# A change to a kernel

A Trainium2 kernel in Tile. Each change is traced through the code before it is run; then its result is given, and at the end why.

## The inputs

The reference program's inputs, by name, type and shape:

~~~text
x: float32 [2708, 512]
adj: float32 [2708, 2708]
L0_gnn_W: float32 [4, 128, 128]
L0_gnn_V: float32 [4, 2, 128, 1]
L0_gnn_enc_bn_gamma: float32 [512]
L0_gnn_enc_bn_beta: float32 [512]
L0_gnn_enc_mlp_W: float32 [512, 512]
L0_gnn_enc_mlp_b: float32 [512]
L0_gnn_enc_mlp_bn_gamma: float32 [512]
L0_gnn_enc_mlp_bn_beta: float32 [512]
L0_gnn_dec_mlp_W: float32 [512, 512]
L0_gnn_dec_mlp_b: float32 [512]
L0_gnn_dec_mlp_bn_gamma: float32 [512]
L0_gnn_dec_mlp_bn_beta: float32 [512]
L1_gnn_W: float32 [512, 512]
L1_gnn_b: float32 [512]
L2_gnn_weight: float32 [512, 512]
L2_gnn_bias: float32 [512]
L2_gnn_node_w: float32 [512, 1]
L2_gnn_edge_w: float32 [512, 512]
L3_gnn_Wq: float32 [512, 512]
L3_gnn_bq: float32 [512]
L3_gnn_Wk: float32 [512, 512]
L3_gnn_bk: float32 [512]
L3_gnn_Wv: float32 [512, 512]
L3_gnn_bv: float32 [512]
~~~

## The kernel

This version passes the check below. Parts that the changes do not touch are left out, as marked.

~~~python
from contextlib import ExitStack, nullcontext
import concourse.bass as bass
import concourse.tile as tile
from concourse import bass_isa, mybir
from concourse._compat import with_exitstack
from concourse.masks import make_identity
F32 = mybir.dt.float32
F32R = mybir.dt.float32r
BF16 = mybir.dt.bfloat16
U8 = mybir.dt.uint8
AF = mybir.ActivationFunctionType
ALU = mybir.AluOpType
AX = mybir.AxisListType
PSUM = bass.MemoryType.PSUM
P = 128
# ... lines 16 to 47 left out
):
    nc = tc.nc
    N, F = x.shape
    H = w0.shape[1]
    C = F // P
    NT = (N + P - 1) // P
    NFULL = N // P
    BLOCKS = [(i * P, min(P, N - i * P)) for i in range(NT)]
    BANK = 512
    Q = 32
    REST = N - NFULL * P
# ... lines 59 to 61 left out
    small = ctx.enter_context(tc.tile_pool(name="small", bufs=4))
# ... lines 63 to 95 left out
        st = small.tile([P, 6], F32, tag="ln_st", name="ln_st")
# ... lines 97 to 108 left out
    NHALF, HB, HP = 2, 3, 2
# ... lines 110 to 117 left out
    DR = P + 1
    PER = BANK // DR
# ... lines 120 to 123 left out
    TURNS = (NB + QUAD - 1) // QUAD
# ... lines 125 to 131 left out
    dram = ctx.enter_context(tc.tile_pool(name="dram", bufs=1, space=bass.MemoryType.DRAM))
# ... lines 133 to 139 left out
    pf = feats.enter_context(tc.tile_pool(name="feat", bufs=1, side="right"))
    with ExitStack() as l0:
        p0 = l0.enter_context(tc.tile_pool(name="l0", bufs=1))
# ... lines 143 to 168 left out
        def project(att, psum):
# ... lines 170 to 248 left out
            def rest(step):
                with tc.issue_after(step.ins):
                    for jt in range(AT_ONCE, NT):
                        values_of(jt)
                    for ci in range(HB, NCH):
                        c0, w = CHUNKS[ci]
                        f1c = att.tile([P, BW], F32, tag="rs", name="f1c")
                        f1_rows(ci, f1c)
                        nc.gpsimd.dma_start(f1_d[:, c0 : c0 + w], f1c[0 : 32 * H : 32, :w])
                    copies(xw[:, NT - 1].rearrange("p h e -> p (h e)"))
                    copies(f2h[:, NT - 1, :])
                    nc.vector.tensor_scalar(bm1, prm_sb[:, MB_DEC, :], 1.0, None, ALU.subtract)
# ... lines 261 to 271 left out
        def attention_pass(values, first, att, psum, finish, f1b=None, blocks=(), spread=None, rest=None):
# ... lines 273 to 288 left out
            def form(hf, p, jt, att, prepare, f1b, tv):
                h0, w = HSPAN[hf]
                j0, n = BLOCKS[jt]
                src = adjT if prepare else adj_d
# ... lines 293 to 321 left out
                for k in range(HP):
                    h = HP * p + k
                    with tc.issue_after(turn.ins) if turn else nullcontext():
                        tanh = nc.scalar.activation(
# ... lines 326 to 328 left out
                            bias=f2h[:n, jt, h : h + 1],
                            scale=0.5,
                        )
                ab = a[:n, :w].unsqueeze(1).to_broadcast([n, HP, w])
                step = nc.vector.scalar_tensor_tensor(tv, tv, GUARD, ab, ALU.add, ALU.mult)
                exp = nc.scalar.activation(tv, tv, AF.Exp, scale=0.5)
# ... lines 335 to 378 left out
                    psum.tile([P, HP, BANK], F32, tag=f"po{q}", name="po", bufs=1)
# ... lines 380 to 384 left out
                    psum.tile([P, BANK], F32, tag=f"psm{k}", name="po", bufs=1)
# ... lines 386 to 388 left out
            later = []
            loads = []
            opening = {}
            po = None
            turns, waiting, held = [], [], []
            parts = [(hf, p) for hf in range(NHALF) for p in range(H // HP)]
            steps = [(part, place) for part in parts for place in range(NT)]
            front = 2 if first else 0
            last_step, rb = None, None
            for k in range(len(steps) + front):
                if k < len(steps):
# ... lines 400 to 431 left out
                    kept = kept_d.get((hf, p, jt))
                    if kept is None or first:
                        rows = n if n == P else HR
                        last_step = form(hf, p, jt, att, prepare, f1b, t[:rows, :, :w])
                        if rest is not None:
                            rest(last_step)
                            rest = None
# ... lines 439 to 450 left out
                if po is None:
                    po = banks()
# ... lines 453 to 460 left out
                waiting.append(lambda a=(1, part, place, t): node_sums(*a))
# ... lines 462 to 475 left out
        def elu(pool, ps, w, bias=None, less=-1.0, dst=None, last=False):
# ... lines 477 to 486 left out
            dst = r if dst is None else dst
# ... lines 488 to 491 left out
        def batch_scale(stats, gamma, name, more=0):
# ... lines 493 to 496 left out
            scale = pf.tile([P, C], F32, name=f"{name}_scale")
            inv_std(scale, mv[:, :, 1], BN_EPS)
            nc.vector.tensor_tensor(scale, scale, prm_sb[:, gamma, :], ALU.mult)
            return scale, mv[:, :, 0]
        ready = [None]
        def batch_shift(scale, mean, beta, name):
            shift = pf.tile([P, C], F32, name=f"{name}_shift")
            nc.vector.tensor_tensor(shift, mean, scale, ALU.mult)
            ready[0] = nc.vector.tensor_tensor(shift, prm_sb[:, beta, :], shift, ALU.subtract)
            return shift
        def small_product(ps, w, v, row):
            for c in range(C):
                nc.tensor.matmul(
                    ps[:1, :F], v[:, c : c + 1], w[:, c, :], start=(c == 0), stop=(c == C - 1)
                )
            nc.vector.tensor_copy(row, ps[:1, :F])
# ... lines 513 to 522 left out
        bias = p0.tile([P, 2, C], F32, name="enc_bias")
        with (
            tc.tile_pool(name="att_a", bufs=2) as att,
            tc.tile_pool(name="ps_a", bufs=1, space=PSUM) as psum,
        ):
            f1b, blocks, spread, rest = project(att, psum)
            mlp_w = []
            ft = feat_tile("ft")
            def keep(hf, p, po, later):
                h0, w = HSPAN[hf]
                if hf == 0 and p == 0:
                    mlp_w.append(load_mlp(enc_wT, "enc_w"))
                kept = []
                all_rows = wide_tile(att, "rows").rearrange("p (k r d) -> p k r d", k=HP, d=P)
                for k in range(HP):
# ... lines 538 to 545 left out
                    for b, g in groups:
                        m = NODES[hf][g[0]][1]
                        src = po[k][b][:m, g[0] % PER * DR : (g[-1] % PER + 1) * DR]
                        src = src.rearrange("p (r e) -> p r e", e=DR)
                        own = rc[:m, g[0] : g[-1] + 1]
                        nc.vector.tensor_scalar(own, src[:, :, P], TINY, None, ALU.max)
                        nc.vector.reciprocal(own, own)
                        nc.vector.tensor_tensor(
                            rows[:m, g[0] : g[-1] + 1, :],
                            src[:, :, :P],
                            own.unsqueeze(2).to_broadcast([m, len(g), P]),
                            ALU.mult,
                        )
                    kept.append((rows, rc))
                def turn(k):
                    h = HP * p + k
                    rows, rc = kept[k]
                    for b in range(TURNS):
                        slots = range(b * QUAD, min(NB, (b + 1) * QUAD))
                        bank = po[1][(TURNS * k + b) % (HB + 1)]
# ... lines 566 to 586 left out
                        dst = ft[:, h, h0 + c0 : h0 + c0 + cw]
                        nc.vector.tensor_copy(dst, bank[:, :cw])
                        later.append(
                            lambda dst=dst, n=TURNS * hf + b: nc.vector.bn_stats(
                                stats[:, h, n, :], dst
# ... lines 592 to 594 left out
            attention_pass(xw, True, att, psum, keep, f1b, blocks, spread, rest)
# ... lines 596 to 602 left out
            for name, w in (("wq", wq), ("wk", wk)):
                for part in range(2):
                    tag = "z" if len(raws) == 3 else "a"
                    t = att.tile([P, HW], F32, tag=tag, name=name, bufs=1 if tag == "z" else 4)
                    t = t[:, : half * F].rearrange("p (c o) -> p c o", c=half)
# ... lines 608 to 613 left out
                    raws.append(t)
            for k, wt in enumerate((wqT, wkT)):
# ... lines 616 to 626 left out
        with (
            tc.tile_pool(name="att_c", bufs=1) as att,
            tc.tile_pool(name="ps_c", bufs=1, space=PSUM) as psum,
        ):
            mqk = emb[:, NT - 3 * C : NT - 2 * C, :]
            def merged(c):
                ps = psum.tile([P, F], F32, tag="misc", name="ps_m", bufs=2)
# ... lines 634 to 641 left out
                nc.scalar.activation(mqk[:, c, :], ps, AF.Copy, scale=qscale)
# ... lines 643 to 645 left out
            pm = small_product(
                psum.tile([P, F], F32, tag="misc", name="ps_shift", bufs=2),
# ... lines 648 to 651 left out
            nc.vector.tensor_tensor(bias[:, 0, :], pm, prm_sb[:, MB_ENC, :], ALU.add)
            nc.vector.tensor_scalar(bias[:, 1, :], bias[:, 0, :], 1.0, None, ALU.subtract)
            for c in range(C):
                if c % 2:
                    nc.scalar.activation(
                        enc_w[:, c, :], enc_w[:, c, :], AF.Copy, scale=scale1[:, c : c + 1]
                    )
                else:
                    nc.vector.tensor_scalar(
                        enc_w[:, c, :], enc_w[:, c, :], scale1[:, c : c + 1], None, ALU.mult
# ... lines 662 to 671 left out
            pu = small_product(
                psum.tile([P, F], F32, tag="misc", name="ps_u", bufs=2),
# ... lines 674 to 677 left out
            nc.scalar.activation(uq, pu, AF.Copy, scale=qscale)
            turned = 0
            for ci, (c0, w) in enumerate(CHUNKS):
                pss = []
                for o in range(C):
                    if o % HP == 0:
                        slot = (C * ci + o) // HP % HB
                        pair = psum.tile([P, HP, BANK], F32, tag=f"po{slot}", name="ps_mlp")
# ... lines 686 to 694 left out
                    pss.append(ps)
                for o in range(C):
                    dst = ft[:, o, c0 : c0 + w]
                    r = elu(
                        att, pss[o][:, :w], w, bias[:, 0, o : o + 1], bias[:, 1, o : o + 1]
                    )
                    nc.vector.scalar_tensor_tensor(
                        dst, dst, scale1[:, o : o + 1], r, ALU.mult, ALU.add
                    )
                    nc.vector.bn_stats(stats[:, o, ci, :], dst)
                while turned < NT and sum(BLOCKS[turned]) <= c0 + w:
                    j0, n = BLOCKS[turned]
# ... lines 707 to 709 left out
                    nc.scalar.copy(emb[:n, turned, :], tp[:n].rearrange("p c d -> p (c d)"))
                    turned += 1
# ... lines 712 to 720 left out
            def centre(pm):
# ... lines 722 to 734 left out
                for c in range(C):
                    nc.vector.scalar_tensor_tensor(
                        w1_held[:, c, :], pm, -1.0 / F, w1_held[:, c, :], ALU.mult, ALU.add
# ... lines 738 to 740 left out
            early = [ci for ci, (c0, w) in enumerate(PIECES) if C * (c0 + w) <= (NT - C) * F]
# ... lines 742 to 746 left out
            def decode(hf, p, po, rb):
# ... lines 748 to 756 left out
                last = p + 1 == H // HP
                final = last and hf == NHALF - 1
                def take(k, q):
                    h = HP * p + k
                    q0, qw = HCH[hf][q]
                    nc.vector.scalar_tensor_tensor(
                        t[:, h, q0 : q0 + qw],
                        po[HB * k + q][:, :qw],
                        scale2[:, h : h + 1],
                        rb[:, k, q0 : q0 + qw],
                        ALU.mult,
                        ALU.mult,
                    )
                def shifted(k, q):
# ... lines 771 to 773 left out
                    nc.vector.scalar_tensor_tensor(
                        y, y, shift2[:, h : h + 1], linked[:, q0 : q0 + qw], ALU.add, ALU.mult
                    )
                def turn(k, q):
# ... lines 778 to 780 left out
                    ps = po[HB * k + q]
# ... lines 782 to 784 left out
                    elu(att, ps[:, :qw], qw, dst=y)
                def mlp(q, o, st, wide, part=None):
                    q0, qw = HCH[hf][q]
                    nth = HB * hf + q
                    if part is not None:
                        q0, qw, nth = q0 + part * (qw // 2), qw // 2, nth + part
                    done = part in (None, 1)
# ... lines 792 to 806 left out
                    r = elu(
# ... lines 808 to 812 left out
                        dst=r,
                        last=final and q + 1 == HB and o + 1 == C and done,
                    )
                    st.setdefault("sums", []).append((t[:, o, q0 : q0 + qw], r, o, nth))
                    def add(dst, y, r, o, nth):
                        nc.vector.tensor_tensor(dst, y, r, ALU.add)
                        nc.vector.bn_stats(stats[:, o, nth, :], dst)
                    if not done:
                        y, r, o, nth = st["sums"].pop()
# ... lines 822 to 834 left out
                if not final:
# ... lines 836 to 838 left out
                    rest = [lambda k=k, q=q: after(k, q) for k in range(HP) for q in range(HB)]
                    for q in range(HB if last else 0):
                        st = {}
                        wide = q + 1 == HB
                        dest = spare if wide else rest
# ... lines 844 to 846 left out
                    return rest
# ... lines 848 to 862 left out
                for q in range(HB):
# ... lines 864 to 871 left out
                    if q == 0:
                        centre(po[0])
# ... lines 874 to 878 left out
                rest = [
# ... lines 880 to 884 left out
                wk_again = rest[0][:, : C * F].rearrange("p (c o) -> p c o", c=C)
                wq_again = rest[1][:, : C * P].rearrange("p (c o) -> p c o", c=C)
                mqk = rest[1][:, C * P : C * P + F]
                w1_sb = pf.tile([P, C, F], F32, tag="mlp_w", name="w1_sb")
                with tc.issue_after(last_dec[0].ins):
# ... lines 890 to 893 left out
                with tc.issue_after(last_dec[0].ins):
                    for o in range(C):
                        nc.tensor.matmul(
                            po[1],
# ... lines 898 to 902 left out
                nc.scalar.activation(mqk, po[1], AF.Copy, scale=qscale)
# ... lines 904 to 910 left out
        nc.vector.tensor_scalar(dsum, dsum, -1.0, float(N), ALU.mult, ALU.add)
# ... lines 912 to 915 left out
    with (
        tc.tile_pool(name="l1", bufs=1) as p1,
        tc.tile_pool(name="l1ps", bufs=2, space=PSUM) as psum,
        ExitStack() as main,
    ):
        hid_hi = p1.tile([P, NT, F], F32R, name="hid_hi")
        hid_lo = p1.tile([P, NT, F], F32R, name="hid_lo")
        nc.gpsimd.memset(hid_hi[:, NT - 1, :].bitcast(F32), 0.0)
        work = main.enter_context(tc.tile_pool(name="l1w", bufs=2))
        with tc.tile_pool(name="l1a", bufs=1) as pre:
# ... lines 926 to 928 left out
            turned = 0
            for ci, (c0, w) in enumerate(PIECES):
                for c in range(C):
                    cols = ot[:, c, c0 : c0 + w]
                    nc.scalar.activation(
                        cols,
                        cols,
                        AF.Identity,
                        bias=shift3[:, c : c + 1],
                        scale=scale3[:, c : c + 1],
                    )
                    nc.vector.tensor_tensor(cols, cols, x_held[ci][:, c, :], ALU.add)
                while turned < NT and sum(BLOCKS[turned]) <= c0 + w:
                    it = turned
                    i0, n = BLOCKS[it]
# ... lines 944 to 946 left out
                    ps = psum.tile([P, F], F32, tag="po1", name="ps_hid")
# ... lines 948 to 951 left out
                    nc.vector.tensor_scalar(less[:n], mean, rstd, -1.0, ALU.mult, ALU.mult)
                    nc.scalar.activation(xs[:n, it, :], rows, AF.Identity, bias=less[:n], scale=rstd)
                    full = pre.tile([P, F], F32, tag="full", name="full")
                    nc.vector.scalar_tensor_tensor(
                        full[:n], ps[:n], rstd, b1_sb[:n], ALU.mult, ALU.add
                    )
                    nc.scalar.copy(hid_hi[:n, it, :], full[:n])
                    nc.vector.tensor_tensor(
# ... lines 960 to 962 left out
                        ALU.subtract,
                    )
                    turned += 1
            nc.gpsimd.dma_start(hid_hi[Q : Q + REST, NT - 1, :], hid_lo[:REST, NT - 1, :])
        feats.close()
        l2_weights = ExitStack()
        pw2 = l2_weights.enter_context(tc.tile_pool(name="l2wt", bufs=1, side="right"))
        G = 4
        later = []
        for g in range(0, NT, G):
# ... lines 973 to 980 left out
            pos = {
                it: psum.tile([P, F], F32, tag=f"po{it - g}", name="ps_nb", bufs=1 + (it - g < 2))
                for it in group
            }
            for jt, (j0, m) in enumerate(BLOCKS):
                if later and jt % 4 == 3:
                    y, n = later.pop(0)
                    layer_norm(y, y, n)
                raw = work.tile([P, G * P], F32, tag="raw", name="raw", bufs=5)
                a = work.tile([P, G * P], F32R, tag="at", name="at", bufs=3)
# ... lines 991 to 994 left out
                with tc.issue_after(ready[0].ins) if g == 0 and jt < 5 else nullcontext():
# ... lines 996 to 999 left out
                for it in group:
                    n = BLOCKS[it][1]
                    at = a[:, (it - g) * P : (it - g) * P + n]
                    for k, half in enumerate(halves):
# ... lines 1004 to 1010 left out
            for it in group:
                n = BLOCKS[it][1]
                y = xs[:n, it, :]
                nc.vector.scalar_tensor_tensor(
                    y, pos[it][:n], rdeg[:n, it : it + 1], y, ALU.mult, ALU.add
                )
                later.append((y, n))
        last_rows = later
    featp = ctx.enter_context(tc.tile_pool(name="featp", bufs=1))
    GROUP = 2
    HF = F // 2
    assert NT % GROUP == 0 and NFULL == NT - 1 and HF == 2 * P
    GROUPS = [[g, g + 1] for g in range(0, NT, GROUP)]
    NG = len(GROUPS)
    REMNANT = NG - 1
    GSPAN = [(g[0] * P, sum(BLOCKS[it][1] for it in g)) for g in GROUPS]
    GW = GROUP * P
    x2_d = dram.tile([N, F], F32, name="x2_d")
    x3_d = dram.tile([N, F], F32, name="x3_d")
    v3_d = dram.tile([N, F], F32, name="v3_d")
# ... lines 1031 to 1034 left out
    def transpose_rows(psum, dst, rows, n, copy):
        tp = psum.tile([P, C, P], F32, tag="tp", name="tp")
        for c in range(C):
            nc.tensor.transpose(tp[:, c, :n], rows[:n, c * P : (c + 1) * P], ident[:n, :n])
        copy(dst, tp[:, :, :n])
    def project_wide(psum, w, xt, width, put):
        for o in range(C):
            ps = psum.tile([P, BANK], F32, tag="tp", name="ps_wide")
# ... lines 1043 to 1051 left out
    def softmax_layer(
        att, psum, later, keys, vals, query, score, weigh, load_rest, finish, mirror, tile_a, lag
    ):
        full, S, apart, vals4, po = vals
        def key_order(gi):
            half = NG // 2 + 1
            late = list(range(half)) + [REMNANT] + list(range(half, REMNANT))
            if not mirror:
                return late if gi else list(range(NG))
            early = [g for g in late if g < gi]
            late = [g for g in late if g >= gi]
            place = {g: (k + 0.5) / len(early) for k, g in enumerate(early)}
            place |= {g: (k + 0.5) / len(late) for k, g in enumerate(late)}
            order = sorted(place, key=place.get)
            assert order[0] != REMNANT
            return order
        kept = {
            (g, gi): dram.tile([GSPAN[gi][1], GW], F32, name=f"scores_{g}_{gi}")
            for gi in range(NG if mirror else 0)
            for g in range(gi)
        }
        def rows_of(g, dst, src):
            if g != REMNANT:
                return [(dst, src.rearrange("(b p) i -> p b i", p=P))]
            return [(dst[:, 0, :], src[:P]), (dst[:REST, 1, :], src[P:])]
        def load_a(a, gi, g):
            c0, w = GSPAN[gi]
            j0, m = GSPAN[g]
            src = adjT[j0 : j0 + m, c0 : c0 + w]
            if g != REMNANT:
                nc.sync.dma_start(a[:, :, :w], src.rearrange("(b p) i -> p b i", p=P))
                return a
            nc.vector.memset(a[:, 1, :], 0.0)
            nc.sync.dma_start(a[:, 0, :w], src[:P])
            for r in range(0, P, Q):
                nc.sync.dma_start(a[r : r + REST, 1, :w], src[P:])
            return a
        def turned(gi, g):
            return mirror and g < gi
        def fetch(t):
            gi, k = divmod(t, NG)
            if k == 0:
                states[gi] = {
                    "gi": gi, "e": [], "a": [], "wa": {}, "t": {}, "mx": {}, "count": [0, 0],
                    "order": key_order(gi),
# ... lines 1097 to 1104 stand in the diff
                load_a(a, gi, g)
                return
            i0, w = GSPAN[gi]
# ... lines 1108 to 1115 stand in the diff
            states[gi]["wa"][k] = load_a(a, gi, states[gi]["order"][k])
        def by_rows(g, *tiles):
            if g != REMNANT:
                return [tiles]
            return [[t[:, 0] for t in tiles], [t[:REST, 1] for t in tiles]]
        def running_max(st, k, kind):
            gi, g, e = st["gi"], st["order"][k], st["e"][k]
            w = GW if kind == "rows" else GSPAN[gi][1]
            part = gi if kind == "rows" else g
            seen = st["mx"].setdefault(kind, [])
            if not seen:
                seen.append(e)
                return
            if len(seen) == 1:
                seen.append(tile_mx(kind))
                src = seen[0]
                if kind == "columns" and g == REMNANT:
                    nc.vector.tensor_copy(seen[1][:, 1, :w], src[:, 1, :w])
            else:
                src = seen[1]
            for d, x, y in by_rows(part, seen[1], src, e):
                nc.vector.tensor_tensor(d[..., :w], x[..., :w], y[..., :w], ALU.max)
        def tile_mx(kind):
            if kind == "rows":
                return tile_a("mx")
            return att.tile([P, GROUP, GW], F32, tag="mx", name="mx", bufs=1)
# ... lines 1142 to 1148 stand in the diff
            c0, w = GSPAN[gi]
            e = st["e"][k]
            ps = psum.tile([P, GROUP, GW], F32, tag="ps_s", name="ps_s")
            own = mirror and g == gi and g != REMNANT
            def block(jb, i):
                j = BLOCKS[GROUPS[g][jb]][0]
                for c in range(C):
                    nc.tensor.matmul(
                        ps[:, jb, i:w],
# ... lines 1158 to 1166 left out
            if own:
                held = att.tile([P, GROUP, GW], F32, tag="x", name="s_own", bufs=4)
                nc.scalar.copy(held[:, 0, :P], ps[:, 0, P:])
            elif g == REMNANT:
                j = BLOCKS[NT - 1][0]
                parts = psum.tile([P, BANK], F32, tag="tp", name="ps_parts")
                for c in range(C):
                    nc.tensor.matmul(
                        parts[c * Q : (c + 1) * Q, :w],
# ... lines 1176 to 1180 left out
                nc.scalar.copy(e[:, 1, :w], parts[:, :w])
            else:
                block(1, 0)
            def rest():
                if own:
                    nc.tensor.transpose(ps[:, 1, :P], held[:, 0, :P], ident)
                elif g == REMNANT:
                    nc.tensor.matmul(
                        ps[:, 1, :w], quarters, e[:, 1, :w], start=True, stop=True
                    )
                if mirror and g > gi:
                    s = att.tile([P, GROUP, GW], F32, tag="x", name="s_raw", bufs=4)
# ... lines 1193 to 1199 stand in the diff
            rest()
        def largest(st):
            gi = st["gi"]
            w = GSPAN[gi][1]
            columns = st["mx"]["columns"]
            if len(columns) == 2:
                mx = columns[1]
                nc.vector.tensor_tensor(mx[:, 0, :w], mx[:, 0, :w], mx[:, 1, :w], ALU.max)
            else:
                e, mx = columns[0], tile_mx("columns")
                nc.vector.tensor_copy(mx[:, 0, :w], e[:, 0, :w])
                nc.vector.tensor_tensor(
                    mx[:REST, 0, :w], mx[:REST, 0, :w], e[:REST, 1, :w], ALU.max
                )
            tp = psum.tile([P, C, P], F32, tag="tp", name="tp_mx")
            nm = small.tile([P, GROUP], F32, tag="nm", name="nm")
            sizes = [BLOCKS[it][1] for it in GROUPS[gi]]
            runs = [(0, GROUP, P)] if gi != REMNANT else [(b, 1, n) for b, n in enumerate(sizes)]
            rows = st["mx"].get("rows")
            if rows:
                nr = small.tile([P, GROUP], F32, tag="nr", name="nr")
# ... lines 1221 to 1225 left out
            for b, n in enumerate(sizes):
# ... lines 1227 to 1235 left out
        def spread(st):
            gi, nm = st["gi"], st["nm"]
            w = GSPAN[gi][1]
            pb = psum.tile([P, BANK], F32, tag="tp", name="pb")
            for b, it in enumerate(GROUPS[gi]):
                n = BLOCKS[it][1]
# ... lines 1242 to 1245 left out
                    start=True,
                    stop=True,
                )
            st["nmax"] = att.tile([P, GW], F32, tag="nmax", name="nmax", bufs=1)
            nc.scalar.copy(st["nmax"][:, :w], pb[:, :w])
        def begin_exp(st, k):
            gi, g = st["gi"], st["order"][k]
            w = GSPAN[gi][1]
            if not turned(gi, g):
# ... lines 1255 to 1262 stand in the diff
                st["sums"] = small.tile([P, GROUP, NG], F32, tag="sums", name="sums", bufs=2)
# ... lines 1264 to 1273 stand in the diff
            e = st["e"][k]
            if turned(gi, g):
                ps = psum.tile([P, GROUP, GW], F32, tag="ps_s", name="ps_e")
                for jb in range(GROUP):
                    for b, it in enumerate(GROUPS[gi]):
                        n = BLOCKS[it][1]
                        nc.tensor.transpose(
                            ps[:, jb, b * P : b * P + n],
# ... lines 1282 to 1317 stand in the diff
            acc = st["acc"]
            nc.vector.tensor_tensor(acc[:, 0, :w], acc[:, 0, :w], acc[:, 1, :w], ALU.add)
            m = st["count"][0]
            pr = psum.tile([P, BANK], F32, tag="tp", name="pr")
            rs = small.tile([P, GROUP], F32, tag="rs", name="rs")
            for b, it in enumerate(GROUPS[gi]):
                n = BLOCKS[it][1]
                own = rs[:n, b : b + 1]
                nc.tensor.matmul(
                    pr[:n, b : b + 1],
                    acc[:, 0, b * P : b * P + n],
# ... lines 1329 to 1338 left out
            st["rs"] = rs
        def one_sum(st, k):
            gi, g = st["gi"], st["order"][k]
            w = GSPAN[gi][1]
            e = st["e"][k]
            last = k == NG - 1
            def product(bank, half, lhsT, rhs, rows=slice(0, P), first=None):
                nc.tensor.matmul(
                    po[bank][rows, half, :],
                    lhsT,
                    rhs,
                    start=(k == 0 and half == 0) if first is None else first,
                    stop=last,
                    skip_group_check=True,
                )
            if gi == REMNANT:
                i = [slice(0, P), slice(w - Q, w)]
                if g != REMNANT:
                    d = st["t"].pop(k).rearrange("p q i -> p (q i)")
                    v0, v1 = full[:, GROUP * g, :], full[:, GROUP * g + 1, :]
# ... lines 1359 to 1364 left out
                    for n, (half, x, v) in enumerate(terms):
                        product(0, half, x[:, i[0]], v, first=(k == 0 and n == 0))
                    for n, (half, x, v) in enumerate(terms):
# ... lines 1368 to 1370 left out
                else:
                    for jb, n in ((0, P), (1, REST)):
# ... lines 1373 to 1385 left out
            i1, i2 = slice(0, P), slice(P, GW)
            if g == REMNANT:
# ... lines 1388 to 1392 left out
                for n, (bank, half, i) in enumerate(((0, 1, i1), (2, 1, i2), (1, 1, i1), (3, 0, i2))):
                    own = slice(n * Q, n * Q + REST)
                    product(bank, half, e[own, 1, i], vals4[own])
                return
            t = st["t"].pop(k)
            v0, v1 = full[:, GROUP * g, :], full[:, GROUP * g + 1, :]
# ... lines 1399 to 1405 left out
        def end(st):
            gi, rs, r = st["gi"], st["rs"], st["r"]
            c = att.tile([P, GROUP, F], F32, tag="c", name="c", bufs=1)
            if gi == REMNANT:
                nc.scalar.copy(c[:, 1, :HF], po[1][:, 0, :])
                picked = psum.tile([P, BANK], F32, tag="tp", name="ps_po4")
                for n in range(C):
                    own = slice((n + 1) * Q - REST, (n + 1) * Q)
                    nc.tensor.matmul(
                        picked[:REST, n // 2 * HF : (n // 2 + 1) * HF],
# ... lines 1416 to 1420 left out
                parts = [po[0].rearrange("p h f -> p (h f)"), picked]
            else:
                at = [[c[:, b, h * HF : (h + 1) * HF] for h in range(2)] for b in range(GROUP)]
                add = lambda d, x, y: nc.vector.tensor_tensor(d, x, y, ALU.add)
                nc.scalar.copy(at[0][0], po[0][:, 0, :])
                add(at[1][1], at[0][0], po[1][:, 0, :])
                add(at[0][0], at[0][0], po[0][:, 1, :])
                add(at[0][1], at[1][1], po[2][:, 0, :])
                add(at[1][0], at[1][1], po[2][:, 1, :])
                add(at[1][1], at[0][1], po[2][:, 1, :])
                add(at[0][1], at[0][1], po[1][:, 1, :])
                add(at[1][0], at[1][0], po[3][:, 0, :])
# ... lines 1433 to 1441 stand in the diff
                states[gi]["r"] = load_rest(gi)
            one_sum(states[gi], k)
            if k == NG - 1:
                end(states.pop(gi))
# ... lines 1446 to 1486 stand in the diff
    hT = key_tile("hT")
    l2_values = ExitStack()
    store = l2_values.enter_context(tc.tile_pool(name="store", bufs=1))
    sup = store.tile([P, NT, F], F32, name="sup")
    natt = const.tile([P, NT], F32, name="natt")
    nc.vector.memset(natt, -3.0e38)
    with (
        tc.tile_pool(name="l2w", bufs=2) as work,
        tc.tile_pool(name="l2ps", bufs=4, space=PSUM) as psum,
    ):
        PRE = [list(range(g, min(g + 3, NT))) for g in range(0, NT - 1, 3)]
        if NT % 3 == 1:
            PRE[-1].append(NT - 1)
        PW = sum(BLOCKS[it][1] for it in PRE[-1])
        for gi, group in enumerate(PRE):
            for y, n in last_rows if gi == 1 else ():
                layer_norm(y, y, n)
            c0, w = group[0] * P, sum(BLOCKS[it][1] for it in group)
            xt = work.tile([P, C, max(PW, 3 * P)], F32, tag="xt", name="xt_g")
            for b, it in enumerate(group):
                n = BLOCKS[it][1]
# ... lines 1508 to 1517 left out
            for b, it in enumerate(group):
                i0, n = BLOCKS[it]
                ps = psum.tile([P, F], F32, tag="pr", name="ps_sup")
# ... lines 1521 to 1529 left out
                xn = work.tile([P, F], F32, tag="xn", name="xn")
                nc.vector.scalar_tensor_tensor(
# ... lines 1532 to 1535 left out
                    ALU.mult,
                    ALU.mult,
# ... lines 1538 to 1540 left out
                nc.gpsimd.dma_start(x2_d[i0 : i0 + n], xs[:n, it, :])
        m1 = small.tile([P, 1], F32, tag="m1", name="m1")
        nc.vector.tensor_reduce(m1, natt, AX.X, ALU.max)
        m2 = small.tile([P, 1], F32, tag="m2", name="m2")
        nc.gpsimd.partition_all_reduce(m2, m1, P, bass_isa.ReduceOp.max)
        nc.vector.tensor_scalar(m2, m2, -1.0, None, ALU.mult)
        s1 = small.tile([P, 1], F32, tag="s1", name="s1")
        nc.scalar.activation(natt, natt, AF.Exp, bias=m2, accum_out=s1)
        s2 = small.tile([P, 1], F32, tag="s2", name="s2")
        nc.gpsimd.partition_all_reduce(s2, s1, P, bass_isa.ReduceOp.add)
# ... lines 1551 to 1557 stand in the diff
        tc.tile_pool(name="att_ps", bufs=2, space=PSUM) as psum,
    ):
        neg_big = att.tile([P, 1], F32, name="neg_big", bufs=1)
        nc.vector.memset(neg_big, NEG_BIG)
        later = []
        held = rows_tile("held").rearrange("p t f -> p (t f)")
        taken = [0]
        def room(size):
            taken[0] += size
            assert taken[0] <= NT * F
            return held[:, taken[0] - size : taken[0]]
        S = room(REMNANT * 3 * HF).rearrange("p (g k f) -> p g k f", g=REMNANT, k=3)
# ... lines 1570 to 1572 left out
        wv_sb = room(C * F).rearrange("p (c o) -> p c o", c=C)
        bv_sb = room(F)
        po = [
            psum.tile([P, GROUP, HF], F32, tag=f"po{b}", name="po", bufs=1) for b in range(4)
        ]
        vals = sup, S, apart, vals4, po
        def combine(g):
            v0, v1 = sup[:, GROUP * g, :], sup[:, GROUP * g + 1, :]
# ... lines 1581 to 1583 left out
            tt(S[:, g, 2, :], b11, b12, ALU.subtract)
            tt(S[:, g, 1, :], S[:, g, 0, :], b11, ALU.subtract)
            tt(b12, b21, S[:, g, 1, :], ALU.subtract)
        def combine_rest():
            v, few = sup[:, NT - 2, :], sup[:REST, NT - 1, :]
            nc.vector.tensor_tensor(apart, v[:, :HF], v[:, HF:], ALU.subtract)
            for n, half in enumerate((0, 1, 1, 0)):
                nc.gpsimd.dma_start(
                    vals4[n * Q : n * Q + REST], few[:, half * HF : (half + 1) * HF]
                )
            own = slice(3 * Q, 3 * Q + REST)
# ... lines 1595 to 1604 stand in the diff
            count = 3 if name == "a_score" else 1
# ... lines 1606 to 1612 stand in the diff
                if gi != REMNANT:
                    nc.sync.dma_start(
                        r, src[i0 : i0 + w].rearrange("(b p) f -> p b f", p=P)
                    )
# ... lines 1617 to 1625 stand in the diff
            def norm():
                layer_norm(y, y, n)
                transpose_rows(psum, hT[:, :, i0 : i0 + n], y, n, nc.scalar.copy)
# ... lines 1629 to 1638 stand in the diff
            att,
            psum,
            later,
            hT,
            vals,
            lambda gi: hT[:, :, GSPAN[gi][0] : GSPAN[gi][0] + GSPAN[gi][1]],
            masked,
            times_adj,
            load_rows(x2_d),
            finish2,
# ... lines 1649 to 1653 left out
        def weights3():
            for o in range(C):
                t = att.tile([P, C, P], F32, tag="x", name=f"mqk{o}", bufs=4)
                nc.sync.dma_start(t, mqk_d[o])
                mqk.append(t)
        def query(gi):
            c0, w = GSPAN[gi]
            q = queries[0].tile([P, C, GW], F32, tag="q", name="q", bufs=2)
            project_wide(
                psum,
                lambda c, o: mqk[o][:, c, :],
                lambda c: hT[:, c, c0 : c0 + w],
                w,
                lambda o, ps: nc.scalar.activation(
                    q[:, o, :w], ps, AF.Identity, bias=uq[:, o : o + 1]
                ),
            )
# ... lines 1671 to 1677 stand in the diff
                layer_norm(y, y, n)
                queue = nc.sync if it in GROUPS[-1] else nc.gpsimd
                queue.dma_start(out[i0 : i0 + n, :], y)
            return [rest]
        step3, _ = softmax_layer(
            att,
            psum,
            later,
            hT,
            vals,
# ... lines 1688 to 1694 stand in the diff
            LAG,
        )
        def reload(g):
            i0, w = GSPAN[g]
            if g != REMNANT:
                nc.gpsimd.dma_start(
                    sup[:, GROUP * g : GROUP * (g + 1), :],
                    v3_d[i0 : i0 + w].rearrange("(b p) f -> p b f", p=P),
                )
            else:
                nc.gpsimd.dma_start(sup[:, NT - 2, :], v3_d[i0 : i0 + P])
                nc.gpsimd.dma_start(sup[:REST, NT - 1, :], v3_d[i0 + P : i0 + w])
        steps = NG * NG
# ... lines 1708 to 1710 left out
        nc.sync.dma_start(bv_sb, bv.partition_broadcast(P))
        final = [g for g in order2(REMNANT) if g != REMNANT]
        for t in range(start3 + steps + LAG):
            if t == steps:
                l2_only.close()
                queries.append(l3_only.enter_context(tc.tile_pool(name="l3q", bufs=1)))
# ... lines 1717 to 1723 left out
            if t == NG:
                combine_rest()
            k = t - (last2 - NG + 1)
            if 0 <= k < NG and order2(REMNANT)[k] != REMNANT:
                reload(order2(REMNANT)[k])
            if 2 <= k < NG + 2:
# ... lines 1730 to 1732 left out
            if later:
                later.pop(0)()
            if k == NG + 3:
                assert not later
                reload(REMNANT)
                combine_rest()
        for work in later:
# ... lines 1740 to 1742 left out
def _laid_out(i):
    import numpy as np
    def cols(v):
        return np.asarray(v).reshape(4, 128).T
# ... lines 1747 to 1759 left out
    return {
        "x": i["x"],
        "xT": np.asarray(i["x"]).T,
        "adj": i["adj"],
        "adjT": np.asarray(i["adj"]).T,
        "w0": w0.transpose(1, 0, 2),
        "w0T": w0.transpose(2, 0, 1),
        "v1": v[:, 0, :, 0].T,
        "v2": v[:, 1, :, 0].reshape(-1),
        "enc_wT": np.asarray(i["L0_gnn_enc_mlp_W"]).T,
        "dec_wT": np.asarray(i["L0_gnn_dec_mlp_W"]).T,
        "prm": np.stack([cols(i[n]) for n in prm], axis=1),
# ... lines 1772 to 1782 left out
def kernel(**inputs):
# ... lines 1784 to 1788 left out
    for name, a in _laid_out(inputs).items():
        a = np.ascontiguousarray(a)
        arrays[f"in_{name}_dram"] = a
        args.append(
            nc.dram_tensor(
                f"in_{name}_dram", a.shape, mybir.dt.from_np(a.dtype), kind="ExternalInput"
            ).ap()
        )
    args.append(
        nc.dram_tensor("out_0_dram", inputs["x"].shape, F32, kind="ExternalOutput").ap()
# ... lines 1799 to 1803 left out
~~~

## The check

Each version is built for the chip and then run in the instruction-level simulator with its race detector on. The run must end, and the outputs must be finite and agree with the reference within bounds. A version can fail by a data race, a semaphore race, a deadlock, NaN or inf, wrong values, a read of memory that it has not written, or a refusal by the build. The simulator fills memory that was never written with NaN and refuses most reads of bytes that still belong to an earlier tile. Tile gives a tile its slot at its first write; tiles of one tag take their slots in the order in which the code first writes them, while other ready work may be reordered; a deadlock over slots is found when the kernel is built. The race detector takes semaphore waits and drains, with what follows from them, as order. Queue order serves between TensorE's matmuls and transposes, except in the row-tile case below; on another engine it does not order a compute instruction's write after an earlier compute instruction's read, whatever the distance. It also counts as data races, when nothing orders them, two engines on one PSUM bank and 32-partition quadrant, reads included; two matmuls from different row tiles of one tiling mode into one bank and quadrant; and two Pool instructions in which different Q7 cores both read or both write the same 16 partitions, the cores being counted from each operand's start partition. A wait on an engine's compute instruction covers its earlier compute instructions. Most reads of SBUF or PSUM bytes last written under another tensor's name are refused, padding included.

## Change 1, to the kernel above

~~~diff
--- before.py
+++ after.py
@@ -1097,8 +1097,6 @@
                 }
             st = states[gi]
             g = st["order"][k]
-            e = att.tile([P, GROUP, GW], F32, tag="e", name="e", bufs=lag + 3)
-            st["e"].append(e)
             a = tile_a()
             st["a"].append(a)
             if not turned(gi, g):
@@ -1108,8 +1106,15 @@
             j0 = GSPAN[g][0]
             for dst, src in rows_of(gi, a, adj[i0 : i0 + w, j0 : j0 + GW]):
                 nc.sync.dma_start(dst, src)
-            for dst, src in rows_of(gi, e, kept[g, gi]):
-                nc.sync.dma_start(dst, src)
+        def fetch_scores(t):
+            gi, k = divmod(t, NG)
+            st = states[gi]
+            g = st["order"][k]
+            e = att.tile([P, GROUP, GW], F32, tag="e", name="e", bufs=lag + 3)
+            st["e"].append(e)
+            if turned(gi, g):
+                for dst, src in rows_of(gi, e, kept[g, gi]):
+                    nc.sync.dma_start(dst, src)
         def fetch_weights(t):
             gi, k = divmod(t, NG)
             a = att.tile([P, GROUP, GW], F32, tag="a", name="a_cols", bufs=4)
@@ -1142,7 +1147,7 @@
         def score_rows(st, k):
             gi, e, a = st["gi"], st["e"][k], st["a"][k]
             for x, y in by_rows(gi, e, a):
-                score(x, x, y)
+                last["scale"] = score(x, x, y)
             running_max(st, k, "rows")
         def score_products(st, k):
             gi, g = st["gi"], st["order"][k]
@@ -1193,7 +1198,9 @@
                     nc.scalar.copy(s, ps)
                     for dst, src in rows_of(g, s, kept[gi, g]):
                         nc.gpsimd.dma_start(src, dst)
-                score(e[:, :, :w], ps[:, :, :w], st["a"][k][:, :, :w])
+                done = score(e[:, :, :w], ps[:, :, :w], st["a"][k][:, :, :w])
+                if mirror:
+                    last["scale"] = done
                 running_max(st, k, "columns")
             if own or g == REMNANT:
                 return rest
@@ -1255,8 +1262,7 @@
                 e = st["e"][k][:, :, :w]
                 nm = st["nmax"][:, :w].unsqueeze(1).to_broadcast([P, GROUP, w])
                 nc.vector.tensor_tensor(e, e, nm, ALU.add)
-                nc.scalar.activation(e, e, AF.Exp)
-                return
+                return nc.scalar.activation(e, e, AF.Exp)
             m = st["count"][0]
             st["count"][0] += 1
             if m == 0:
@@ -1264,10 +1270,11 @@
             for b, it in enumerate(GROUPS[gi]):
                 n = BLOCKS[it][1]
                 e = st["e"][k][:n, b, :]
-                nc.scalar.activation(
+                done = nc.scalar.activation(
                     e, e, AF.Exp, bias=st["nm"][:n, b : b + 1],
                     accum_out=st["sums"][:n, b, m : m + 1],
                 )
+            return done
         def end_exp(st, k):
             gi, g = st["gi"], st["order"][k]
             w = GSPAN[gi][1]
@@ -1282,36 +1289,37 @@
                             e[:n, b, jb * P : (jb + 1) * P],
                             ident[:n, :n],
                         )
-                weigh(e[:, :, :w], ps[:, :, :w], st["wa"].pop(k)[:, :, :w])
+                done = weigh(e[:, :, :w], ps[:, :, :w], st["wa"].pop(k)[:, :, :w])
             else:
                 acc = st.get("acc")
                 if acc is None:
                     acc = st["acc"] = att.tile([P, GROUP, GW], F32, tag="acc", name="acc", bufs=1)
                     if g != REMNANT:
-                        nc.vector.tensor_copy(acc[:, :, :w], e[:, :, :w])
+                        done = nc.vector.tensor_copy(acc[:, :, :w], e[:, :, :w])
                     else:
                         nc.vector.tensor_copy(acc[:, 0, :w], e[:, 0, :w])
                         nc.vector.memset(acc[:, 1, :w], 0.0)
-                        nc.vector.tensor_copy(acc[:REST, 1, :w], e[:REST, 1, :w])
+                        done = nc.vector.tensor_copy(acc[:REST, 1, :w], e[:REST, 1, :w])
                 else:
                     for d, x in by_rows(g, acc, e):
-                        nc.vector.tensor_tensor(d[..., :w], d[..., :w], x[..., :w], ALU.add)
+                        done = nc.vector.tensor_tensor(d[..., :w], d[..., :w], x[..., :w], ALU.add)
                 if weigh:
-                    weigh(e[:, :, :w], e[:, :, :w], st["wa"].pop(k)[:, :, :w])
+                    done = weigh(e[:, :, :w], e[:, :, :w], st["wa"].pop(k)[:, :, :w])
             if g != REMNANT:
                 t = att.tile([P, 2 * GROUP, P], F32, tag="T", name="T", bufs=2)
                 if gi == REMNANT:
                     d = t.rearrange("p q i -> p (q i)")[:, :w]
-                    nc.vector.tensor_tensor(d, e[:, 1, :w], e[:, 0, :w], ALU.subtract)
+                    done = nc.vector.tensor_tensor(d, e[:, 1, :w], e[:, 0, :w], ALU.subtract)
                 else:
                     q = e.rearrange("p j (i c) -> p (j i) c", c=P)
                     sub = lambda d, x, y: nc.vector.tensor_tensor(d, x, y, ALU.subtract)
                     sub(t[:, 0:2, :], q[:, 1:4:2, :], q[:, 0:2, :])
                     sub(t[:, 2, :], q[:, 3, :], t[:, 0, :])
-                    sub(t[:, 3, :], q[:, 2, :], t[:, 2, :])
+                    done = sub(t[:, 3, :], q[:, 2, :], t[:, 2, :])
                 st["t"][k] = t
             if k == NG - 1:
                 row_sums(st)
+            return done
         def row_sums(st):
             gi = st["gi"]
             w = GSPAN[gi][1]
@@ -1433,9 +1441,10 @@
                 parts = [c[:, 0, :], c[:, 1, :]]
             for b, it in enumerate(GROUPS[gi]):
                 n = BLOCKS[it][1]
-                later.extend(finish(it, parts[b][:n], rs[:n, b : b + 1], r[:n, b, :]))
-        states = {}
+                later.extend(finish(it, parts[b][:n], rs[:n, b : b + 1], r[:n, b, :], c[:, b, :]))
+        states, last = {}, {}
         total = NG * NG
+        ahead = AHEAD if mirror else 1
         def sum_step(t):
             gi, k = divmod(t, NG)
             if k == NG - 2:
@@ -1446,41 +1455,56 @@
         def at(t):
             return (states[t // NG], t % NG) if 0 <= t < total else (None, None)
         def step(t):
-            for u in range(AHEAD) if t == 0 else ():
+            for u in range(ahead) if t == 0 else ():
                 fetch(u)
-            if 0 <= t + AHEAD < total:
-                fetch(t + AHEAD)
-            if weigh and 0 <= t + AHEAD + 1 - lag < total:
-                fetch_weights(t + AHEAD + 1 - lag)
+            if 0 <= t + ahead < total:
+                fetch(t + ahead)
+            for u in range(1) if t == 0 else ():
+                fetch_scores(u)
+            if 0 <= t + 1 < total:
+                fetch_scores(t + 1)
             front = t + 2 - lag
+            if weigh and 0 <= front < total:
+                fetch_weights(front)
+            def behind(*which):
+                stack = ExitStack()
+                for name in which if mirror else ():
+                    if name in last:
+                        stack.enter_context(tc.issue_after(last[name].ins))
+                return stack
             st, k = at(front)
             opens = k == 0
             if st and not opens:
-                begin_exp(st, k)
+                with behind("scale"):
+                    last["exp"] = begin_exp(st, k)
             before, kb = at(front - 1)
             if before:
-                end_exp(before, kb)
+                last["formed"] = end_exp(before, kb)
             now, kn = at(t)
             rest = None
             if now:
                 g = now["order"][kn]
                 if kn == 0:
                     now["q"] = query(now["gi"])
-                if turned(now["gi"], g):
-                    score_rows(now, kn)
-                else:
-                    rest = score_products(now, kn)
+                with behind("exp", "formed"):
+                    if turned(now["gi"], g):
+                        score_rows(now, kn)
+                    else:
+                        rest = score_products(now, kn)
             early = opens and turned(st["gi"], st["order"][0])
             if early:
-                begin_exp(st, 0)
+                with behind("scale"):
+                    last["exp"] = begin_exp(st, 0)
             if 0 <= t - lag < total:
                 sum_step(t - lag)
             if rest:
-                rest()
+                with behind("formed"):
+                    rest()
             if opens:
                 spread(st)
                 if not early:
-                    begin_exp(st, 0)
+                    with behind("scale"):
+                        last["exp"] = begin_exp(st, 0)
             if now and kn == NG - 1:
                 largest(now)
         return step, key_order
@@ -1551,7 +1575,7 @@
         nc.vector.reciprocal(s2, s2)
         nc.vector.tensor_scalar(natt, natt, s2, None, ALU.mult)
     l2_weights.close()
-    AHEAD = 1
+    AHEAD = 2
     LAG = NG + 2
     with (
         tc.tile_pool(name="att", bufs=2) as att,
@@ -1595,10 +1619,13 @@
             nc.gpsimd.dma_start(less4[own], few[:, HF:])
             nc.vector.tensor_tensor(vals4[own], vals4[own], less4[own], ALU.subtract)
         def masked(e, ps, a):
-            nc.scalar.activation(a, a, AF.Identity, bias=neg_big[: a.shape[0]], scale=1.0e30)
+            done = nc.scalar.activation(
+                a, a, AF.Identity, bias=neg_big[: a.shape[0]], scale=1.0e30
+            )
             nc.vector.scalar_tensor_tensor(e, a, NEG_BIG, ps, ALU.max, ALU.min)
+            return done
         def times_adj(d, e, a):
-            nc.vector.tensor_tensor(d, e, a, ALU.mult)
+            return nc.vector.tensor_tensor(d, e, a, ALU.mult)
         l2_only, l3_only = ExitStack(), ExitStack()
         rows_pool = l2_only.enter_context(tc.tile_pool(name="l2rows", bufs=1))
         def tile2(name="a_score"):
@@ -1606,7 +1633,7 @@
             return rows_pool.tile([P, GROUP, GW], F32, tag=name, name=name, bufs=count)
         def tile3():
             return att.tile([P, GROUP, GW], F32, tag="a", name="a_cols", bufs=4)
-        def load_rows(src):
+        def load_rows(src, bias=None):
             def load(gi):
                 i0, w = GSPAN[gi]
                 r = att.tile([P, GROUP, F], F32, tag="r", name="r", bufs=1)
@@ -1617,9 +1644,13 @@
                 else:
                     nc.sync.dma_start(r[:, 0, :], src[i0 : i0 + P])
                     nc.sync.dma_start(r[:REST, 1, :], src[i0 + P : i0 + w])
+                if bias is not None:
+                    for b, it in enumerate(GROUPS[gi]):
+                        x = r[: BLOCKS[it][1], b, :]
+                        nc.vector.tensor_tensor(x, x, bias[: x.shape[0]], ALU.add)
                 return r
             return load
-        def finish2(it, po, rs, y):
+        def finish2(it, po, rs, y, v):
             i0, n = BLOCKS[it]
             nc.vector.tensor_tensor(rs, rs, natt[:n, it : it + 1], ALU.mult)
             nc.vector.scalar_tensor_tensor(y, po, rs, y, ALU.mult, ALU.add)
@@ -1629,10 +1660,8 @@
             def project():
                 ps = psum.tile([P, F], F32, tag="tp", name="ps_v")
                 project_rows(ps, hT[:, :, i0 : i0 + n], wv_sb, n)
-                v = att.tile([P, F], F32, tag="T", name="v3", bufs=2)
                 nc.scalar.copy(v[:n], ps[:n])
                 nc.gpsimd.dma_start(v3_d[i0 : i0 + n], v[:n])
-                nc.gpsimd.tensor_tensor(y, y, bv_sb[:n], ALU.add)
                 nc.gpsimd.dma_start(x3_d[i0 : i0 + n], y)
             return [norm, project]
         step2, order2 = softmax_layer(
@@ -1671,7 +1700,7 @@
             return q[:, :, :w]
         def biased(e, ps, a):
             nc.vector.scalar_tensor_tensor(e, a, 2.0, ps, ALU.mult, ALU.add)
-        def finish3(it, po, rs, y):
+        def finish3(it, po, rs, y, _):
             i0, n = BLOCKS[it]
             nc.vector.scalar_tensor_tensor(y, po, rs, y, ALU.mult, ALU.add)
             def rest():
@@ -1688,7 +1717,7 @@
             query,
             biased,
             None,
-            load_rows(x3_d),
+            load_rows(x3_d, bv_sb),
             finish3,
             False,
             tile3,
~~~

### Trace

1. The diff in order.
 - `fetch` loses the allocation of `e` (tag "e", bufs `lag + 3`) and the load from `kept`.
 - New `fetch_scores` allocates `e` and, for turned pairs, loads it from `kept[g, gi]`.
 - `score_rows` and the `rest` of `score_products` record the score's instruction in `last["scale"]`.
 - `begin_exp` and `end_exp` return their last ACT or Vector instruction.
 - `end` passes `c[:, b, :]` (tag "c", bufs 1) to `finish`; `last` and `ahead` are new.
 - `step` fetches `ahead` steps early, fetches scores one step early, and wraps parts in `behind(...)`, that is `issue_after`.
 - `AHEAD` goes from 1 to 2.
 - `masked` and `times_adj` return instructions.
 - `load_rows` may add `bias` to `r` (tag "r", bufs 1).
 - `finish2` drops its tile `v3` (tag "T", bufs 2) and the Pool add of `bv_sb`.
 - `finish3` takes one more argument; layer 3 loads with `load_rows(x3_d, bv_sb)`.

2. Is `e` allocated in the same order and number? At t = 0, `fetch_scores(0)` then `fetch_scores(1)`; at t, `fetch_scores(t + 1)`. The old code with `AHEAD = 1` reached the same index at the same step. At a middle t, live tiles run from t - lag (read by `sum_step(t - lag)` later in this step) to t + 1, which is lag + 2 tiles against lag + 3 slots. The last trip stops at `t + 1 < total`. `st["e"].append(e)` keeps index k aligned, since k runs upward.

3. Could `kept[g, gi]` be read before it is written? The read sits in `fetch_scores(t + 1)`, not in `fetch`. Its place, before the scores of step t, is the one that the old `fetch(t + 1)` had. Writers are the `nc.gpsimd.dma_start(src, dst)` lines of pass g, and `rest()` is always called in its own step. For `gi = g + 1, k = 0` the order comes from `key_order`, which is unchanged, so the read keeps its distance from the write.

4. Do three "a_score" slots suffice for a lead of two? `count = 3 if name == "a_score" else 1`. At t = 0 the fetches are a0, a1, then a2: three slots. At step t, `fetch(t + 2)` needs the slot of a(t - 1), whose only readers are the scores of step t - 1, already traced, including a delayed `rest`. Tiles t, t + 1 and t + 2 fill three exactly. The "mx" tile is another tag with one slot. After `fetch(total - 1)` at step total - 3 nothing more is taken, and the last reader is at step total - 1, before `l2_only.close()` at `t == steps`.

5. Layer 3 uses `tile3`, tag "a" with four slots, shared with `fetch_weights`. There `mirror` is False, so `ahead` is 1 and the old lead stands. For layer 2, the old weight index was `t + AHEAD + 1 - lag` = t + 2 - lag; the new one is `front`, the same number. Its `states[gi]` exists, as front is behind t, and it is popped only in `sum_step` at t - lag. The rate of "a" tiles is therefore as before; the tile is consumed by `end_exp` at front - 1 one step later.

6. Are states ready? `fetch(t + 2)` creates `states[gi]` at k = 0, before `fetch_scores(t + 1)` reads `states[gi]["order"]`. At t = 0 both initial fetches precede `fetch_scores(0)`. For `k == NG - 1`, `states.pop(gi)` happens lag steps after the score, untouched.

7. Could the `issue_after` edges close a cycle? Each target in `last` is an instruction already traced when the block opens: `behind("scale")` opens before `begin_exp` overwrites "exp"; `behind("exp", "formed")` opens before the scores overwrite "scale". `if name in last` covers the first trips. So all new edges point backward in the trace, and bind only instructions on the target's engine. A deadlock would then need a slot whose release waits on later code; steps 2, 4 and 8 show none.

8. Is `c` safe as the home of `v`? Its slot is single, and `project` of one pass is traced before the next `end` writes `c`. `end` adds four items (norm and project for two blocks), popped one per trip from the loop. The same `project` reads `y`, a slice of `r`, also single-slotted and rewritten at `k == NG - 2`, one step earlier than the next `c`. That tighter bound covers `c`. Within a pass, `scalar_tensor_tensor(y, po, rs, y, ...)` reads `c[:, b, :]` before the deferred `nc.scalar.copy(v[:n], ps[:n])` overwrites it; Tile orders that write after the read. For the remnant the parts are PSUM, and `c[:, 1, :HF]` feeds only the products into `picked`, traced inside `end`.

9. Is anything unwritten read? The DMA takes `v[:n]`, all F columns, just written by the copy, under the name "c". No padding of `c` is read. The ScalarE copy goes from PSUM to SBUF, a legal pair.

10. Is the bias still added once? `finish2` now stores `y` bare in `x3_d`, and the layer 3 load adds `bias[: x.shape[0]]` to each block of `r` before `finish3` uses it. `x3_d` has that one printed reader. `bv_sb` is loaded by `nc.sync.dma_start(bv_sb, ...)` before the loop and is its own `room(F)` range. For the remnant `x = r[:REST, 1, :]`, both inputs start at partition 0, so the different-quadrant hazard that the Trainium skill gives under VectorE does not arise. Sum order per element is the same pair, residual plus bias, before the attention term.

11. Does every returned name exist? `done` in `end_exp` is set on each branch: turned, first, remnant first, and accumulating. `biased` returns None, but `if mirror` keeps it out of `last`, and `score_rows` runs only in turned steps. In `one_sum`, `last = k == NG - 1` is a local and does not touch the dictionary. `masked` returns its ScalarE activation, so "scale" and "exp" are both ACT, and "formed" is Vector.

12. Space: "T" was 4 × 128 × 4 = 2048 bytes beside `v3` at F = 512, also 2048 bytes, so dropping `v3` changes nothing, and no tag grows. The "T" slots: formed at t + 1 - lag, popped at t - lag, two live.

13. No fault is found. The riskiest access is the write of `v` into `c`, closed by the tighter reuse of `r` at `k == NG - 2`; next is the three-slot "a_score" lead, exactly full. The loop's left-out lines could still hold a surprise, but the forecast is that the version passes.

Verdict before the run: it passes the check (chance of passing: 87 in 100).

### Result

The version passed the check.

## Why change 1 passed

A near version deadlocked:

~~~text
DeadlockException: Deadlock detected!
Tile a_cols_13737 (needed by I-13738, InstDMACopy from kernel.py::1082) is waiting for a slot of tag 'a' of pool 'att' (bufs=4); all of that tag's slots are held by a_cols_13654, a_cols_13671, a_cols_13673, a_cols_13717.
Tile v3_13550 (needed by I-13551, InstTensorCopy from kernel.py::1664) is waiting for a slot of tag 'x' of pool 'att' (bufs=4); all of that tag's slots are held by mqk0_13429, mqk1_13431, mqk2_13433, mqk3_13435.
Tile r_14474 (needed by I-14475, InstDMACopy from kernel.py::1641) is waiting for a slot of tag 'r' (without tag= or offset=, a tile's tag is its name) of pool 'att' (bufs=1); all of that tag's slots are held by r_13888.
[cut]
~~~

From that version to this one:

~~~diff
--- before.py
+++ after.py
@@ -1442,5 +1442,5 @@
             for b, it in enumerate(GROUPS[gi]):
                 n = BLOCKS[it][1]
-                later.extend(finish(it, parts[b][:n], rs[:n, b : b + 1], r[:n, b, :]))
+                later.extend(finish(it, parts[b][:n], rs[:n, b : b + 1], r[:n, b, :], c[:, b, :]))
         states, last = {}, {}
         total = NG * NG
@@ -1651,5 +1651,5 @@
                 return r
             return load
-        def finish2(it, po, rs, y):
+        def finish2(it, po, rs, y, v):
             i0, n = BLOCKS[it]
             nc.vector.tensor_tensor(rs, rs, natt[:n, it : it + 1], ALU.mult)
@@ -1661,5 +1661,4 @@
                 ps = psum.tile([P, F], F32, tag="tp", name="ps_v")
                 project_rows(ps, hT[:, :, i0 : i0 + n], wv_sb, n)
-                v = att.tile([P, F], F32, tag="x", name="v3", bufs=4)
                 nc.scalar.copy(v[:n], ps[:n])
                 nc.gpsimd.dma_start(v3_d[i0 : i0 + n], v[:n])
@@ -1702,5 +1701,5 @@
         def biased(e, ps, a):
             nc.vector.scalar_tensor_tensor(e, a, 2.0, ps, ALU.mult, ALU.add)
-        def finish3(it, po, rs, y):
+        def finish3(it, po, rs, y, _):
             i0, n = BLOCKS[it]
             nc.vector.scalar_tensor_tensor(y, po, rs, y, ALU.mult, ALU.add)
~~~

The change could most easily have broken at the place of the `v3` tile. In the near version `finish2` took it with `tag="x", name="v3", bufs=4`, and its message says `v3_13550` waits while all four "x" slots are held by `mqk0_13429` to `mqk3_13435`. `weights3` takes those four, and `query` reads `mqk[o]` in every layer 3 pass, so a slot opens only after the last query. Likely that query cannot be reached: layer 3 needs the rows that `reload` brings from `v3_d`, which `v3` must first fill. The waits on "a" and "r" are likely downstream; the printout is cut.

Here `later.extend(finish(..., c[:, b, :]))` hands over a tile already held, so `project` asks for no slot for `v`. `c` is free by then: `scalar_tensor_tensor(y, po, rs, y, ...)` has read the block before the deferred copy. The single "c" slot must be given back before the next `end`, but `project` also reads `y` in the single "r" slot, wanted one step sooner at `k == NG - 2`. The deciding rule, that a tile waits at its first write for a released slot of its tag, is from the check and the message.

On a chip. No chip run of this version is shown, and a pass in the simulator leaves that open.

The trace in hindsight. The forecast was right. Step 8 decided it: it followed `v` into `c`, found the read before the overwrite and the tighter reuse of `r`. No step that the forecast rests on proved false; step 1 is loose, since at `k == NG - 1` `row_sums` issues a Vector add after the `done` that `end_exp` returns. Recounted: lag + 2 live "e" tiles against lag + 3; three "a_score" slots exactly full; four deferred items per layer 2 pass; 2048 bytes for "T" and for the old `v3`. Step 7 closed deadlock on the slots of steps 2, 4 and 8 and did not examine tag "x", where the near version stuck. Steps 2 and 5 count one layer alone; the overlap set by `start3` rests on left-out lines. The pass settles the doubts on slots, issue edges and reuse of `c` for this build.

To carry over. When deferred work takes or moves a scratch tile, check which tiles of that tag are first written before it and when they are released; if they hold all of that tag's slots and the last reader of each depends on that deferred work, the slots deadlock, while reusing a held tile needs its earlier reads and its next reuse checked.
